# A change to a kernel

A Trainium2 kernel in raw Bass. Each change is traced through the code before it is run; then its result is given, and at the end why.

## The inputs

The reference program's inputs, by name, type and shape:

~~~text
x: float32 [3125, 128]
src: int32 [103125]
dst: int32 [103125]
edge_attr_16: float32 [103125, 16]
edge_weight: float32 [103125]
L0_gnn_W_enc: float32 [128, 128]
L0_gnn_b_enc: float32 [128]
L0_gnn_bn_gamma: float32 [128]
L0_gnn_bn_beta: float32 [128]
L0_gnn_bn_mean: float32 [128]
L0_gnn_bn_var: float32 [128]
L0_gnn_W1: float32 [128, 128]
L0_gnn_b1: float32 [128]
L0_gnn_W2: float32 [128, 128]
L0_gnn_b2: float32 [128]
L1_gnn_W_neigh: float32 [128, 128]
L1_gnn_W_self: float32 [128, 128]
L1_gnn_b_self: float32 [128]
L2_gnn_weights: float32 [5, 128, 128]
L2_gnn_biases: float32 [5, 128]
L2_gnn_edge_ws: float32 [5, 128, 16]
L2_gnn_edge_bs: float32 [5, 128]
L3_gnn_W: float32 [128, 128]
L3_gnn_edge_w: float32 [16, 128]
L3_gnn_b: float32 [128]
~~~

## The kernel

This version passes the check below. Parts that the changes do not touch are left out, as marked.

~~~python
from contextlib import ExitStack
import concourse.bass as bass
from concourse import mybir
import numpy as np
F32 = mybir.dt.float32
BF16 = mybir.dt.bfloat16
FP8 = mybir.dt.float8e4
I32 = mybir.dt.int32
ALU = mybir.AluOpType
ACT = mybir.ActivationFunctionType
AX = mybir.AxisListType
P = 128
N = 3125
NT = -(-N // P)
NP = NT * P
# ... lines 16 to 32 left out
U = 8
NU = -(-ET // U)
ELU = E - (NU - 1) * U * P
WIN = 76
# ... lines 37 to 42 left out
WOFF = 22
CH = 4
CHUNKS = [(c, min(CH, NT - c)) for c in range(0, NT, CH)]
# ... lines 46 to 57 left out
DUMP = NP
# ... lines 59 to 86 left out
def quick_program(nc, a, out, verdict, sems):
    with ExitStack() as ctx:
# ... lines 89 to 96 left out
        ident, ones, iota = (const[:, i * P:(i + 1) * P] for i in range(3))
        A8 = sb("A8", [P, NT, NP], FP8)
        X = sb("X", [P, NT, P])
# ... lines 100 to 104 left out
        big = sb("big", [P, 4 * NT * P])
# ... lines 106 to 115 left out
        vec = sb("vec", [P, 9])
# ... lines 117 to 134 left out
        past = work[0:NU, 3 * NT * P:3 * NT * P + 3 * NP // 2].bitcast(BF16).rearrange("p (b n) -> p b n", b=3)
        WRAW = big[:, 3800:4056].rearrange("p (b f) -> p b f", b=2)
        EWR = big[:, 4056:4136].rearrange("p (l k) -> p l k", l=5)
        enc_t = big[:, 9000:9000 + 2 * CH * P].rearrange("p (b n) -> p b n", b=2)
        less = big[0:NU, 5050:5050 + U * P]
        next_i = big[0:NU, 6200:6201].bitcast(I32)
        src_row = big[0:NU, 12400:12400 + P].bitcast(BF16).rearrange("u (k c) -> u k c", k=2)
        high_i = big[0:NU, 12540:12540 + P].bitcast(I32)
        pos_i = big[0:NU, 1000:1000 + 2 * U * P].bitcast(I32).rearrange("p (a c) -> p a c", a=2)
        pos_f = T[0:NU, 0:2 * U, :].rearrange("p (a g) c -> p a (g c)", a=2)
        dst_u = pos_f[:, 1, :]
        base = dis_e
        iota_low16 = big[:, 7700:7700 + CG * P // 2].bitcast(BF16).rearrange("p (l c) -> p l c", c=CG)
        iota_pair16 = big[:, 8724:8724 + CG * NT].bitcast(BF16).rearrange("p (j c) -> p j c", c=CG)
        low_odd = big[:, 9200:9200 + CG * P // 2].bitcast(BF16).rearrange("p (l c) -> p l c", c=CG)
        low_even = hot_low[:, :, :].rearrange("p b (l c) -> p (b l) c", c=CG)
        pair_low = [low_even, low_odd]
        pair_high = [hot_high[:, b, :, :].rearrange("p a x -> p (a x)").rearrange("p (j c) -> p j c", c=CG) for b in range(2)]
        low_row = big[0:NU, 3100:3100 + U * P // 2].bitcast(BF16)
        low_in = big[:, 0:4 * U * P // 2].bitcast(BF16).rearrange("p (r c) -> p r c", r=4)
        most = big[:, 2048:2048 + NP // 2].bitcast(BF16)
        high_e = big[:, 3648:3648 + NU * U // 2].bitcast(BF16)
        picked = big[:, 4060:4060 + 2 * U * NT].rearrange("p (c j) -> p c j", j=NT)
        flat = T3[:, :, :, :].rearrange("p a b c -> p (a b c)")[:, 0:5 * 2 * PAIRS * SLOTS].rearrange(
            "p (k j s) -> p k j s", k=5, j=2 * PAIRS)
        wlists = T3[:, :, :, :].rearrange("p a b c -> p (a b c)")[:, 0:5 * COLS].rearrange("p (k m) -> p k m", k=5)
        t3_rest = T3[:, :, :, :].rearrange("p a b c -> p (a b c)")[:, 5 * COLS:]
        n_low = CA_WEIGHT * COLS // CB
        minus_low = t3_rest[:, 0:2 * n_low].bitcast(F32)
        squares = t3_rest[:, 2 * n_low:2 * n_low + CA_WEIGHT * P]
        lists = big[:, 0:5 * COLS // 2].bitcast(BF16).rearrange("p (k m) -> p k m", k=5)
        zero_i = big[0:3, 4200:4200 + 6 * SLOTS].bitcast(I32)
        bias = big[0:1, 11800:11800 + 4 * P].rearrange("p (r f) -> p r f", r=4)
        sq_row = big[0:1, 4500:4500 + NP]
        scratch = big[:, 7700:7700 + NP].bitcast(BF16).rearrange("p (b n) -> p b n", b=2)
        AW = big[:, :].rearrange("p (b j c) -> p b j c", b=4, j=NT)
        T3B = big[:, NP:NP + 3 * NT * P // 2].bitcast(BF16).rearrange("p (j k f) -> p j k f", j=NT, k=3)
        AUG = big[0:KA, 0:NP]
        ea_u = big[:, NP:NP + 3 * P].rearrange("p (b t k) -> p b t k", b=3, t=U)
        ea_two = big[:, 8000:8000 + 3 * 2 * P].rearrange("p (b t k) -> p b t k", b=3, t=2 * U)
        eas = big[:, 8768:8768 + 2 * 2 * U * ROW].rearrange("p (b t k) -> p b t k", b=2, t=2 * U)
        eas_parts = big[:, 11300:11300 + 3 * 2 * U * ROW].bitcast(BF16).rearrange("p (b t n k) -> p b t n k", b=2, t=2 * U, n=3)
        hot_two = [h[:, 0:2 * U * WIN].rearrange("p (t w) -> p t w", t=2 * U) for h in (
            hot_low[:, :, :].rearrange("p b x -> p (b x)"), hot_high[:, :, :, :].rearrange("p b a x -> p (b a x)"))]
        hot_d = big[:, NP + 900:NP + 900 + 3 * U * WIN].rearrange("p (b t w) -> p b t w", b=3, t=U)
# ... lines 180 to 191 stand in the diff
        roots_d = nc.dram_tensor("quick_roots", [3, NP], F32).ap()
        table_d = nc.dram_tensor("quick_table", [NP, P], F32).ap()
        wlist_d = nc.dram_tensor("quick_wlist", [P, 5, COLS], BF16).ap()
        two_d = nc.dram_tensor("quick_two", [2, NU * P], BF16).ap()
        loaded = sem("loaded")
        filled = sem("filled")
        pads_in = sem("pads_in")
        table_in = sem("table_in")
        const_in = sem("const_in")
        dst_in = sem("dst_in")
        src_in = sem("src_in")
        set_up = sem("set_up")
        (ZEROS, X_TAIL, ROWS_READY, BN, LOW_ROW, IDENT, WEIGHTS, CHECKED, ROOTS, LISTS, TABLE, SCALES, EDGE_SCALES, NORMS,
         ONES_2) = range(1, 16)
        pos_ready = sem("pos_ready")
        pos_turned = sem("pos_turned")
        turned_taken = sem("turned_taken")
        past_ready = sem("past_ready")
        past_used = sem("past_used")
        w_turned = sem("w_turned")
        enc_ready = sem("enc_ready")
        back_ready = sem("back_ready")
        back_taken = sem("back_taken")
        root_asked = sem("root_asked")
        root_done = sem("root_done")
        dve_done = sem("dve_done")
        lists_in = [sem(f"lists_in{r}") for r in range(len(LIST_TILES))]
        flat_ready = sem("flat_ready")
        turn_ready = sem("turn_ready")
        turn_taken = sem("turn_taken")
        wl_out = sem("wl_out")
        wl_in = sem("wl_in")
        lows_ready = sem("lows_ready")
        squared = sem("squared")
        low_ready = sem("low_ready")
        high_ready = sem("high_ready")
        hot_ready = sem("hot_ready")
        hot_used = sem("hot_used")
        grp_free = sem("grp_free")
        adj_ready = sem("adj_ready")
        pair_hot = sem("pair_hot")
        pair_used = sem("pair_used")
        pair_free = sem("pair_free")
# ... lines 235 to 262 left out
        aug_rows = sem("aug_rows")
# ... lines 264 to 324 left out
        def _(sp):
# ... lines 326 to 349 left out
            load(base[:, :], a["c_base"].broadcast_to([P, NU * U]), src_in)
            sp.wait_ge(set_up, X_TAIL)
            load(X[:, 0:NT - 1, :], a["x"][0:(NT - 1) * P, :].rearrange("(j p) f -> p j f", p=P))
            load(X[0:NLAST, NT - 1, :], a["x"][(NT - 1) * P:N, :])
# ... lines 354 to 356 left out
            load(W[:, 9, :], a["L3_gnn_W"])
            load(WRAW[:, 0, :], a["L1_gnn_W_neigh"])
            load(WRAW[:, 1, :], a["L1_gnn_W_self"])
            load(EWR[:, :, :], a["L2_gnn_edge_ws"].rearrange("l d e -> d l e"))
            load(WEDGE[EK:EK + 1, :, :], a["L2_gnn_edge_bs"].rearrange("(o l) d -> o l d", o=1))
            load(WEDGE[KA - 2:KA - 1, :, :], a["L2_gnn_biases"].rearrange("(o l) d -> o l d", o=1))
            load(WEDGE[KA - 1:KA, :, :], a["L2_gnn_edge_bs"].rearrange("(o l) d -> o l d", o=1))
            for i, n in enumerate(("L0_gnn_b_enc", "L0_gnn_b1", "L0_gnn_b2", "L1_gnn_b_self")):
                load(bias[:, i, :], a[n].rearrange("(o d) -> o d", o=1))
            for i, n in enumerate(("L0_gnn_bn_gamma", "L0_gnn_bn_beta", "L0_gnn_bn_mean", "L0_gnn_bn_var", "L0_gnn_b_enc")):
                load(vec[:, i:i + 1], a[n].rearrange("(d o) -> d o", o=1), slow=True)
            sp.wait_ge(set_up, LOW_ROW)
            sp.dma_start(low_d.rearrange("o (u c) -> (o u) c", u=NU), low_row).then_inc(low_row_out, 16)
            sp.dma_start(two_d.rearrange("k (u c) -> u k c", u=NU), src_row).then_inc(low_row_out, 16)
            sp.wait_ge(set_up, ROOTS)
            for k in (1, 2):
                sp.dma_start(WEDGE[k * ROW:(k + 1) * ROW, :, :], WEDGE[0:ROW, :, :]).then_inc(aug_rows, 16)
            sp.dma_start(roots_d[0:1, :].rearrange("o (j p) -> p (o j)", p=P), deg[:, SQ, :],
                         allow_slow_non_contiguous=True).then_inc(sq_in, 16)
            sp.wait_ge(sq_in, 16)
            sp.wait_ge(turn_taken, 10)
            sp.dma_start(sq_row, roots_d[0:1, :]).then_inc(sq_in, 16)
            sp.dma_start(wlist_d[:, :, :], lists[:, :, :]).then_inc(wl_out, 16)
            def low_load(u, r):
                sp.dma_start(low_in[:, r, :], low_d[0:1, bass.ds(u * (U * P), U * P)].broadcast_to([P, U * P])
                             ).then_inc(low_got[r], 16)
            sp.wait_ge(low_row_out, 32)
            sp.wait_ge(wl_out, 16)
            sp.wait_ge(set_up, LISTS)
            for r in range(4):
                low_load(r, r)
            with sp.Fori(0, NU // 4 - 1) as i:
                for r in range(4):
                    sp.wait_ge(low_made, i * 4 + (r + 1))
                    low_load(i * 4 + (r + 4), r)
            sp.wait_ge(low_made, NU - 4)
            low_load(NU - 1, 0)
            sp.wait_ge(set_up, SCALES)
            sp.dma_start(roots_d[1:2, :].rearrange("o (j p) -> p (o j)", p=P), deg[:, SQ2, :],
                         allow_slow_non_contiguous=True).then_inc(row_in, 16)
            sp.dma_start(roots_d[2:3, :].rearrange("o (j p) -> p (o j)", p=P), deg[:, DIS2, :],
                         allow_slow_non_contiguous=True).then_inc(row_in, 16)
            sp.wait_ge(p_ready, first_item["gcn2"] + item_count["gcn2"])
            sp.dma_start(wlists[:, :, :], wlist_d[:, :, :]).then_inc(wl_in, 16)
# ... lines 401 to 407 stand in the diff
                sp.dma_start(ea_u[:, r, :, :], ea_d[bass.ds(u * (U * P), U * P), :].rearrange(
                    "(p t) k -> p t k", p=P)).then_inc(ea_in[r], 16)
            def triples(lo, hi):
                with sp.Fori(lo, hi) as i:
                    for r in range(3):
                        unit(i * 3 + r, r, i * 3 + (r + 1 + NS))
            def store(c, w):
                whole = w if c + w < NT else w - 1
                if whole:
                    sp.dma_start(out[c * P:(c + whole) * P, :].rearrange("(j p) f -> p j f", p=P),
                                 X[:, c:c + whole, :]).then_inc(stored, 16)
                if whole < w:
                    sp.dma_start(out[(NT - 1) * P:N, :], X[0:NLAST, NT - 1, :]).then_inc(stored, 16)
            def step_load(at, r3, taken):
                sp.wait_ge(ea_taken, taken)
                sp.dma_start(ea_two[:, r3, :, :].rearrange("p (v t) k -> p v (t k)", v=2),
                             ea_d[bass.ds(at * (2 * U * P), 2 * U * P), :].rearrange("(v p t) k -> p v (t k)", v=2, p=P)
                             ).then_inc(ea_in[r3], 16)
            with sp.Fori(0, NS // 3 - 1) as i:
                for r in range(3):
                    step_load(i * 3 + r, r, i * 3 + (r + 1))
            for s in range(NS // 3 * 3 - 3, NS - 1):
                step_load(s, s % 3, s + 1)
            sp.wait_ge(ea_taken, NS)
            first, full, r3 = (NU - 1) * U * P, ELU // U, (NS - 1) % 3
            sp.dma_start(ea_two[0:full, r3, 0:U, :], ea_d[first:first + full * U, :].rearrange(
                "(p t) k -> p t k", t=U)).then_inc(ea_in[r3], 16)
            sp.dma_start(ea_two[full:full + 1, r3, 0:ELU - full * U, :], ea_d[first + full * U:E, :].rearrange(
                "(p t) k -> p t k", p=1)).then_inc(ea_in[r3], 16)
            sp.wait_ge(ewb_zero, 1)
            for t in range(U):
                sp.dma_start(EWB[t * EK:(t + 1) * EK, t, :], a["L3_gnn_edge_w"]).then_inc(ewb_zero, 16)
            for m, k in enumerate(table_items):
                if m == len(table_items) - 1:
                    sp.wait_ge(p_ready, final[-1] + 1)
                    sp.dma_start(src_two, two_d[:, :]).then_inc(two_in, 16)
                c, w = items[k][1:3]
                sp.wait_ge(*z_taken(k))
                sp.dma_start(table_d[c * P:(c + w) * P, :].rearrange("(j p) f -> p j f", p=P),
                             T[:, c:c + w, :]).then_inc(xw_out, 16)
            sp.wait_ge(ea_taken, NS + 3)
            triples(0, 5 * 2)
            for b in range(2, 6):
                triples(5 * b, 5 * b + 5)
# ... lines 452 to 467 left out
        def wide(ap, n):
            return ap.unsqueeze(2).broadcast_to([ap.shape[0], ap.shape[1], n])
        def windows():
            step, over = USTEP * UB, WIN - USTEP
            copies, adds = [], []
            for b in range(-(-NU // UB)):
                lo = over if b else WOFF
                hi = min(step + over, NP - (step * b - WOFF))
                copies.append((b, lo, hi, step * b - WOFF + lo))
# ... lines 477 to 505 left out
        def _(v):
            n = [0]
            def link(ins, wait=True):
                n[0] += 1
                ins.then_inc(dve_done, 1)
                if wait:
                    v.wait_ge(dve_done, n[0])
            tt, ts = v.tensor_tensor, v.tensor_scalar
# ... lines 514 to 524 left out
            link(v.memset(X[:, NT - 1, :], 0.0))
# ... lines 526 to 528 left out
            link(tt(iota_n.rearrange("p (j c) -> p j c", j=NT), iota.unsqueeze(1).broadcast_to([P, NT, P]),
                    wide(tile_base, P), ALU.add), False)
            link(ts(node_id[:, :], tile_base, own_row, None, ALU.add), False)
# ... lines 532 to 534 left out
            for i in range(BLOCKS):
# ... lines 536 to 538 left out
                ts(past[:, i % 3, :], iota_n[0:NU, :], pos_f[:, 1, last:last + 1], None, ALU.is_gt).then_inc(past_ready, 1)
# ... lines 540 to 546 left out
            link(ts(vec[:, 5:6], vec[:, 3:4], EPS, None, ALU.add))
# ... lines 548 to 560 left out
            link(v.reciprocal(vec[:, 7:8], vec[:, 6:7]))
            link(tt(vec[:, 7:8], vec[:, 7:8], vec[:, 0:1], ALU.mult))
            link(tt(vec[:, 8:9], vec[:, 7:8], vec[:, 2:3], ALU.mult))
            link(tt(vec[:, 8:9], vec[:, 1:2], vec[:, 8:9], ALU.subtract))
            v.sem_inc(set_up, 1)
            link(ts(high_i, pos_i[:, 0, :].rearrange("u (p t) -> u t p", t=U)[:, HT, :], 32 * P - P, None, ALU.bitwise_and))
            link(v.tensor_copy(src_row[:, 1, :], high_i), False)
            link(ts(pos_i[:, 0, :], pos_i[:, 0, :], P - 1, None, ALU.bitwise_and))
# ... lines 569 to 571 left out
            link(v.tensor_copy(iota_b[:, :], iota), False)
# ... lines 573 to 583 left out
            link(v.tensor_reduce(flags[0:NU, 0:1], less[:, :], AX.X, ALU.max), False)
            link(ts(unit_at[:, 1:2], own_row, float(USTEP), float(-WOFF), ALU.mult, ALU.add))
            link(ts(unit_at[:, 2:3], unit_at[:, 1:2], float(WIN), None, ALU.add))
# ... lines 587 to 590 left out
            def in_list(c, w):
                sl = slice(c, c + w)
                link(tt(M1[:, sl, :], RAW[:, sl, 4 * SLOTS:6 * SLOTS], wide(node_id[:, sl], P), ALU.is_equal))
                link(v.tensor_reduce(deg[:, DEG_IN, sl], M1[:, sl, :], AX.X, ALU.add), False)
            def list_of(c, w):
                sl = slice(c, c + w)
                one, two = M2[:, sl, 0:SLOTS], M2[:, sl, SLOTS:2 * SLOTS]
                link(v.scalar_tensor_tensor(out=M2[:, sl, :], in0=RAW[:, sl, 0:2 * SLOTS], scalar=1.0, in1=M1[:, sl, :],
                                            op0=ALU.add, op1=ALU.mult))
                link(tt(one, one, two, ALU.add))
                link(ts(two.bitcast(I32), one, -1.0, None, ALU.add))
                link(ts(one.bitcast(I32), two.bitcast(I32), P - 1, None, ALU.bitwise_and))
                link(v.tensor_copy(flat[:, 0, sl, :], one.bitcast(I32)))
                link(ts(one.bitcast(I32), two.bitcast(I32), 7, None, ALU.arith_shift_right))
                link(v.tensor_copy(flat[:, 1, sl, :], one.bitcast(I32)))
                link(tt(M2[:, sl, :], RAW_W[:, sl, :], M1[:, sl, :], ALU.mult))
                link(tt(one, one, two, ALU.add))
                link(v.tensor_copy(flat[:, 2, sl, :], one))
                link(tt(two, one, flat[:, 2, sl, :], ALU.subtract))
                link(v.tensor_copy(flat[:, 3, sl, :], two))
                link(tt(flat[:, 4, sl, :], two, flat[:, 3, sl, :], ALU.subtract))
            link(v.memset(flat[:, :, NT, :], 0.0))
            link(v.memset(flat[:, 1, NT, :], -1.0))
            for r, (c, w) in enumerate(LIST_TILES):
                v.wait_ge(lists_in[r], 16 * w)
                in_list(c, w)
                if c + w == NT:
                    v.wait_ge(dve_done, n[0])
                    link(v.tensor_reduce(flags[:, 1:2], deg[:, DEG_IN, :], AX.X, ALU.max), False)
                    link(ts(deg[:, IN1, :], deg[:, DEG_IN, :], 1.0, None, ALU.add))
                    link(v.tensor_copy(root[:, 0, 0:NT], deg[:, IN1, :]))
                    v.sem_inc(root_asked, 1)
                list_of(c, w)
                if c + w in (16, NT):
                    v.sem_inc(flat_ready, 1)
            link(ts(deg[:, INV, :], deg[:, DEG_IN, :], 1.0, None, ALU.max))
            link(v.reciprocal(deg[:, INV, :], deg[:, INV, :]), False)
            link(v.reciprocal(deg[:, DISSQ, :], deg[:, IN1, :]), False)
            v.wait_ge(root_done, 2)
            link(v.tensor_copy(deg[:, SQ, :], root[:, 1, 0:NT]), False)
            link(v.reciprocal(deg[:, DIS, :], root[:, 1, 0:NT]))
            v.sem_inc(set_up, 1)
            v.wait_ge(back_taken, len(CHUNKS))
# ... lines 634 to 640 stand in the diff
                return tt(hot_low[:, b, 0:n_c * P].rearrange("p (c l) -> p c l", c=n_c),
                          iota_b[:, :].unsqueeze(1).broadcast_to([P, n_c, P]),
                          wide(lists[:, 0, bass.ds(m, n_c)], P), ALU.is_equal)
            def high_hot(b, m, lists):
                return tt(hot_high[:, b, 0, :].rearrange("p (c j) -> p c j", c=CB),
                          iota_b[:, 0:NT].unsqueeze(1).broadcast_to([P, CB, NT]),
                          wide(lists[:, 1, bass.ds(m, CB)], NT), ALU.is_equal)
            A8_words = A8[:, :, :].rearrange("p j n -> p (j n)").bitcast(I32).rearrange("p (j n) -> p j n", j=NT)
            link(v.memset(A8_words[:, :, ((NT - 1) * P + CLAST) // 4:], 0))
            link(v.tensor_copy(iota_low16, wide(iota_b[:, :], CG)), False)
            link(v.tensor_copy(iota_pair16, wide(iota_pair, CG)))
            v.wait_ge(turn_taken, 2)
            def pair_hots(b, m):
                def same(k, n):
                    return lists[:, k, bass.ds(m, CG)].unsqueeze(1).broadcast_to([P, n, CG])
                tt(pair_low[b], iota_low16, same(0, P), ALU.is_equal)
                return tt(pair_high[b], iota_pair16, same(1, 2 * NT), ALU.is_equal)
            with v.Fori(0, NGRP // 2) as i:
                for b in range(2):
                    v.wait_ge(pair_used, i * 4 + (2 * b + 1))
                    pair_hots(b, (i * 2 + b) * CG).then_inc(pair_hot, 1)
            v.wait_ge(pair_used, NBAT + 3)
            v.wait_ge(wl_out, 16)
            v.sem_inc(set_up, 1)
            link(ts(dis_e[:, :].bitcast(I32), src_e[:, :], 7, None, ALU.arith_shift_right))
            link(v.tensor_copy(high_e, dis_e[:, :].bitcast(I32)))
            v.wait_ge(pair_free, NBAT + 4)
            for j in range(NT):
                tt(A8[:, j, j * P:(j + 1) * P], A8[:, j, j * P:(j + 1) * P], ident_b[:, :], ALU.add, saturate=False).then_inc(adj_ready, 1)
            def split(st):
                base = SPLITS.index(st) * NSG
                def rest(g):
                    v.wait_ge(hi_ready, base + g + 1)
                    sl = GROUPS[g]
                    tt(T[:, sl, :], T[:, sl, :], T3[:, sl, 0, :], ALU.subtract).then_inc(r_ready, 1)
                def last(g):
                    v.wait_ge(mid_ready, base + g + 1)
                    sl = GROUPS[g]
                    tt(T3[:, sl, 2, :], T[:, sl, :], T3[:, sl, 1, :], ALU.subtract).then_inc(t3_ready, 1)
                for g in range(NSG):
                    rest(g)
                    if g:
                        last(g - 1)
                last(NSG - 1)
            def take(st, scale, tiles=None):
                for k in range(first_item[st], first_item[st] + item_count[st]) if tiles is None else [tiles]:
                    c, w = items[k][1:3]
                    v.wait_ge(z_ready, k + 1)
                    for i in range(w):
                        ins = v.scalar_tensor_tensor(out=X[:, c + i, :], in0=z_bank(k)[:, i * P:(i + 1) * P],
                                                     scalar=deg[:, scale, c + i:c + i + 1], in1=X[:, c + i, :],
                                                     op0=ALU.mult, op1=ALU.add)
# ... lines 693 to 695 left out
            def low_unit(u):
# ... lines 697 to 699 left out
                ts(hot_low[:, u % 2, :], low_in[:, u % 4, :], own_row, None, ALU.is_equal).then_inc(low_made, 1)
            def high_pair(b):
                w = min(2 * U, NU * U - 2 * U * b)
                link(tt(hot_high[:, b % 2, 0:2, :].rearrange("p a (c j) -> p (a c) j", j=NT)[:, 0:w, :],
                        iota_b[:, 0:NT].unsqueeze(1).broadcast_to([P, w, NT]),
# ... lines 705 to 707 left out
            def look_pair(b):
# ... lines 709 to 723 left out
                link(v.tensor_reduce(dis_e[:, 2 * U * b:2 * U * b + w], picked[:, 0:w, :], AX.X, ALU.add))
            def stats_of(c, w):
                for i in range(w):
                    ins = v.bn_stats(stats[:, c + i, :], X[:, c + i, :])
# ... lines 728 to 732 left out
            def deviations():
                v.wait_ge(dve_done, n[0])
                link(ts(root[:, 0, 0:NT], mv[:, :, 1], EPS, None, ALU.add))
# ... lines 736 to 739 left out
            def norm(out_t):
                deviations()
                for j in range(NT):
                    ins = ts(out_t[:, j, :], X[:, j, :], mv[:, j, 0:1], sd[:, 0, j:j + 1], ALU.subtract, ALU.mult)
# ... lines 744 to 762 left out
            link(v.tensor_reduce(flags[:, 8:9], most[:, :], AX.X, ALU.max), False)
            link(v.tensor_reduce(flags[:, 3:4], deg[:, DEG_OUT1, :], AX.X, ALU.max), False)
# ... lines 765 to 780 left out
            def self_add(k):
                c, w = items[k][1:3]
                v.wait_ge(z_ready, k + 1)
                tt(X[:, c:c + w, :], z_bank(k)[:, 0:w * P].rearrange("p (t f) -> p t f", t=w), T[:, c:c + w, :],
                   ALU.add).then_inc(z_free_dve, 1)
            v.wait_ge(wl_in, 16)
            def neigh_batch(b, at, m):
# ... lines 788 to 791 left out
                tt(hot_high[:, b, 1:4, :].rearrange("p k (c j) -> p k c j", c=CB),
                   hot_high[:, b, 0:1, :].rearrange("p k (c j) -> p k c j", c=CB).broadcast_to([P, 3, CB, NT]),
                   wlists[:, 2:5, bass.ds(m, CB)].unsqueeze(3).broadcast_to([P, 3, CB, NT]),
# ... lines 795 to 812 left out
            for to, scale in ((t_shift, t_scale), (sd[:, 1, :], sd[:, 0, :])):
                link(v.scalar_tensor_tensor(out=to, in0=mv[:, :, 0], scalar=-1.0, in1=scale, op0=ALU.mult, op1=ALU.mult))
# ... lines 815 to 819 left out
            def step(k, owed):
# ... lines 821 to 828 left out
                tt(hot_two[k % 2][:, 0:n_t, :], iota[:, 0:WIN].unsqueeze(1).broadcast_to([P, n_t, WIN]),
                   wide(rel_e[:, 2 * U * k:2 * U * k + n_t], WIN), ALU.is_equal)
# ... lines 831 to 838 left out
            def bank_taken(b):
                v.wait_ge(unit_used, (min(UB * b + UB, NU) - 1) // 2 + 1 + 2)
                _, lo, hi, node = copies[b]
                link(v.tensor_copy(AUG[0:3 * ROW, node:node + hi - lo], ps[0:3 * ROW, 4 + b % 4, lo:hi]), False)
                for _, lo, hi, node in adds[b - 1:b] if b else []:
                    link(tt(AUG[0:3 * ROW, node:node + hi - lo], AUG[0:3 * ROW, node:node + hi - lo],
                            ps[0:3 * ROW, 4 + b % 4, lo:hi], ALU.add), False)
# ... lines 846 to 855 left out
            def chunk_last(l, m):
                c, w = CHUNKS[m]
                v.wait_ge(mid_ready, chunk_base(l) + m + 1)
                to = parts_of(f"edge{l}")
                tt(to[:, c:c + w, 2, :], T[:, c:c + w, :], to[:, c:c + w, 1, :], ALU.subtract).then_inc(t3_ready, 1)
# ... lines 861 to 877 left out
            v.wait_ge(aug_rows, 64)
            link(v.memset(EWB[:, :, :], 0.0))
            v.sem_inc(ewb_zero, 1)
            for l in range(2, 5):
                for m in range(len(CHUNKS)):
                    chunk_rest(l, m)
                    if m:
                        chunk_last(l, m - 1)
                chunk_last(l, len(CHUNKS) - 1)
            def norm_tiles(c, w):
                v.wait_ge(dve_done, n[0])
                link(ts(root[:, 0, 0:w], mv[:, c:c + w, 1], EPS, None, ALU.add))
                v.sem_inc(root_asked, 1)
                roots[0] += 1
                v.wait_ge(root_done, roots[0])
                link(v.reciprocal(sd[:, 0, c:c + w], root[:, 1, 0:w]))
                for j in range(c, c + w):
                    ins = ts(X[:, j, :], X[:, j, :], mv[:, j, 0:1], sd[:, 0, j:j + 1], ALU.subtract, ALU.mult)
                link(ins)
            v.wait_ge(x_scaled, NT)
            for m, (c, w) in enumerate(CHUNKS):
                take("edge4", DIS2, final[m])
                norm_tiles(c, w)
                v.sem_inc(x_ready, 1)
            link(ts(flags[:, 5:6], flags[:, 1:2], float(SLOTS), None, ALU.is_gt))
            link(ts(flags[:, 3:4], flags[:, 3:4], 256.0, None, ALU.is_gt))
            link(ts(flags[:, 8:9], flags[:, 8:9], 15.0, None, ALU.is_gt))
            link(v.memset(flags[:, 1:2], 0.0))
            link(v.tensor_reduce(sd[:, 1, 0:1], flags[:, :], AX.X, ALU.max))
            v.sem_inc(flag_go, 1)
            link(v.memset(ones_2, 1.0))
            v.sem_inc(set_up, 1)
            for r in range(3):
                v.tensor_copy(idx[:, r, :], src_e[:, r * U:(r + 1) * U]).then_inc(idx_ready, 1)
            def hot_src_of(r, k):
                v.wait_ge(src_spread, k)
                for j in range(0, NT, GT):
                    ins = tt(hot_src[:, r, j:j + GT, :], ps[:, 5, 0:P].unsqueeze(1).broadcast_to([P, GT, P]),
                             wide(node_id[:, j:j + GT], P), ALU.is_equal)
                ins.then_inc(hot_src_ready, 1)
            def table_rest(m):
                c, w = CHUNKS[m]
                v.wait_ge(hi_ready, chunk_base(5) + m + 1)
                tt(T[:, c:c + w, :], T[:, c:c + w, :], T3[:, c:c + w, 0, :], ALU.subtract).then_inc(r_ready, 1)
            def table_last(m):
# ... lines 923 to 928 stand in the diff
            for m in range(len(CHUNKS)):
                table_rest(m)
            for m in range(len(CHUNKS)):
                table_last(m)
            v.wait_ge(flag_mm, 1)
# ... lines 934 to 941 stand in the diff
                windows_of_unit(u, r).then_inc(hotd_ready, 1)
                if ahead:
                    v.wait_ge(tile_summed, k)
                    hot_src_of((r + 2) % 3, k + 2)
                v.wait_ge(rows_got[r], got_n)
                if more:
                    v.tensor_copy(idx[:, r, :], src_e[:, bass.ds((u + 3) * U, U)]).then_inc(idx_ready, 1)
                for h in range(2):
                    v.wait_ge(e_ready, k2 + h)
                    if h:
                        v.wait_ge(tile_in, k)
                    sl = G[:, r, 4 * h:4 * h + 4, :]
                    tt(sl, sl, ps[:, 7, :].rearrange("p (t f) -> p t f", t=4), ALU.mult).then_inc(msg_ready, 1)
                    if h == 0:
                        v.sem_inc(ea_taken, 1)
            def triples(lo, hi):
                with v.Fori(lo, hi) as i:
                    for r in range(3):
                        product_unit(i * 3 + r, r, i * 3 + (r + 1), i * 6 + (2 * r + 1), i * (16 * HT) + 16 * HT)
            def last_units(lo, hi):
                for u in range(lo, hi):
                    product_unit(u, u % 3, u + 1, 2 * u + 1, 16 * HT * (u // 3 + 1), ahead=u + 2 < NU, more=u + 3 < NU)
# ... lines 964 to 970 stand in the diff
                v.sem_inc(sum_taken, 1)
            def finish(ms):
                for m in ms:
                    c, w = CHUNKS[m]
                    v.wait_ge(sum_done, m + 1)
                    link(tt(X[:, c:c + w, :], X[:, c:c + w, :],
                            ps[:, 2 + m // 6, 0:w * P].rearrange("p (t f) -> p t f", t=w), ALU.add))
                    stats_of(c, w)
                c = CHUNKS[ms[0]][0]
                norm_tiles(c, sum(CHUNKS[m][1] for m in ms))
                v.sem_inc(out_ready, 1)
            triples(0, 6)
            windows_out(0)
            triples(6, 11)
            windows_out(1)
            for b in range(2, 6):
                triples(5 * b + 1, 5 * b + 3)
                finish([b - 2])
                triples(5 * b + 3, 5 * b + 6)
                windows_out(b)
            triples(31, 32)
            last_units(96, 99)
            finish([4])
            last_units(99, NU)
            windows_out(6)
            finish([5, 6])
        @block.scalar
        def _(act):
            def root_of():
                roots[0] += 1
                act.wait_ge(root_asked, roots[0])
                act.activation(root[:, 1, :], root[:, 0, :], ACT.Sqrt).then_inc(root_done, 1)
            def move(k):
                act.wait_ge(p_ready, k + 1)
                if before(k) is not None:
                    act.wait_ge(z_ready, before(k) + 1)
                w = items[k][2] * P
                act.copy(PTc[:, slot[k], 0:w], p_bank(k)[:, 0:w]).then_inc(pt_ready, 1)
            def take(k):
                st, c, w, _ = items[k]
                act.wait_ge(z_ready, k + 1)
                scale = {"gcn1": DISSQ}.get(st, DIS2SQ)
                if st == "enc":
                    if place[k] >= 2:
                        act.wait_ge(back_ready, place[k] - 1)
                    to = enc_t[:, slot[k], 0:w * P]
                    act.activation(to, z_bank(k)[:, 0:w * P], ACT.Relu, bias=vec[:, 4:5]).then_inc(z_free_act, 1)
                    act.wait_ge(*z_taken(k))
                    act.activation(to, to, ACT.Identity, scale=vec[:, 7:8], bias=vec[:, 8:9]).then_inc(enc_ready, 1)
# ... lines 1020 to 1060 left out
            act.activation(vec[:, 6:7], vec[:, 5:6], ACT.Sqrt).then_inc(root_done, 1)
# ... lines 1062 to 1078 left out
            for m in range(10):
# ... lines 1080 to 1084 left out
                to = lists[:, k, half * 8 * P:half * 8 * P + w]
                act.copy(to, psb[:, 4 + m % 4, 0:w]).then_inc(turn_taken, 1)
            def from_group(g, out_a, out_b):
                for h, to in enumerate((out_a, out_b)):
                    ins = act.copy(to, ps[:, 4 + 2 * g + h, 0:CG * NT].rearrange("p (c j) -> p j c", c=CG))
# ... lines 1090 to 1169 left out
            for j in range(NT):
                ins = act.activation(T[:, j, :], X[:, j, :], ACT.Identity, scale=t_scale[:, j:j + 1], bias=t_shift[:, j:j + 1])
# ... lines 1172 to 1203 left out
            def state(j):
                act.activation(X[:, j, :], X[:, j, :], ACT.Identity, scale=sd[:, 0, j:j + 1],
# ... lines 1206 to 1256 left out
            def triples(lo, hi):
                with act.Fori(lo, hi) as i:
# ... lines 1259 to 1273 left out
        def _(pe):
# ... lines 1275 to 1306 left out
            def product(k):
# ... lines 1308 to 1311 left out
                if st == "edge0":
                    pe.wait_ge(aug_rows, 64)
# ... lines 1314 to 1321 left out
                for i in range(w):
                    to = z_bank(k)[:, i * P:(i + 1) * P]
                    nodes = slice((c + i) * P, (c + i + 1) * P)
                    if st == "self":
                        mm(to, ones[0:1, :], bias[:, 3, :], start=i == 0, stop=False, skip_group_check=True)
                    elif st in ("gcn1", "gcn2"):
                        mm(to, sq_row[:, nodes], bias[:, wi, :], start=i == 0, stop=False, skip_group_check=True)
                    elif not alone:
                        mm(to, AUG[:, nodes], WEDGE[:, wi - 4, :], start=i == 0, stop=False,
# ... lines 1331 to 1354 left out
            def aug_unit(u):
# ... lines 1356 to 1361 left out
                for t in range(half * U, half * U + U):
                    ins = mm(ps[0:3 * ROW, 4 + b % 4, at:at + WIN], eas_parts[:, k % 2, t, :, :].rearrange("p n k -> p (n k)"),
# ... lines 1364 to 1405 left out
            for k in range(len(CHUNKS)):
                turn(k, X)
# ... lines 1408 to 1536 left out
            for k in last_layer:
                if items[k][0] == "edge4":
                    spread(k, owed=owed if k == last_layer[0] else None)
                else:
                    pe.wait_ge(x_ready, 4 + place[k])
                    turn(k, X)
# ... lines 1543 to 1572 left out
            def product_unit(b, col, r, u, i):
# ... lines 1574 to 1598 left out
                for t in range(U):
                    if t == 4:
                        pe.wait_ge(msg_ready, u * 2 + 3)
                    ins = mm(ps[:, b % 2, bass.ds(col, WIN)], G[:, r, t, :], hot_d[:, r, t, :],
                             start=False, stop=False, skip_group_check=True)
                ins.then_inc(gathered_used, 1)
            def triples(b, lo, hi):
                with pe.Fori(lo, hi) as i:
                    for r in range(3):
                        product_unit(b, i * (3 * USTEP) + r * USTEP, r, i * 3 + (b * UB + r), i)
            def sums_turned(m):
                c, w = CHUNKS[m]
                for i in range(w):
                    ins = pe.transpose(ps[:, 2 + m // 6, i * P:(i + 1) * P], sum_t[:, (c + i) * P:(c + i + 1) * P], ident)
# ... lines 1613 to 1631 left out
def steps():
    out = [("turn", "X", "PT"), ("dense", 0)]
    for st, kind, scale, loop in ((1, NONE, "dis", True), (2, NONE, "dis", True)):
        out += [("sum", kind, scale, loop), ("turn", "AG", "PT"), ("dense", st)]
    out += [("turn", "X", "XT"), ("sum", WEIGHT, "inv", False), ("turn", "AG", "PT")]
# ... lines 1637 to 1639 left out
    out += [("turn", "X", "PT"), ("dense", 9), ("sum", PROD, None, False), ("final",)]
# ... lines 1641 to 1654 left out
def general_program(nc, a, out, verdict, sems):
    with ExitStack() as ctx:
# ... lines 1657 to 1661 left out
        ident, ones, iota, tril = (const[:, i * P:(i + 1) * P] for i in range(4))
        dump_row = const[:, 4 * P:4 * P + 1]
        sels = sb("sels", [PK, 4, P])
        X = sb("X", [P, NT, P])
# ... lines 1666 to 1668 left out
        PT = sb("PT", [P, NP])
        XT = sb("XT", [P, NP])
        AUG = sb("AUG", [P, NP])
# ... lines 1672 to 1694 left out
        before = sb("before", [P, P])
# ... lines 1696 to 1713 left out
        table = nc.dram_tensor("table", [NP, P], F32).ap()
        sums = nc.dram_tensor("sums", [NP + P, P], F32).ap()
# ... lines 1716 to 1778 left out
        def _(sp):
            with sp.If(wanted(sp) == 1):
# ... lines 1781 to 1797 left out
                for i, n in enumerate(("L0_gnn_bn_gamma", "L0_gnn_bn_beta", "L0_gnn_bn_mean", "L0_gnn_bn_var", "L3_gnn_b")):
                    load(rows[:, i, :], a[n].rearrange("(o d) -> o d", o=1).broadcast_to([P, P]))
                sp.wait_ge(dve_done, 8)
                load(X[:, 0:NT - 1, :], a["x"][0:(NT - 1) * P, :].rearrange("(j p) f -> p j f", p=P))
                load(X[0:NLAST, NT - 1, :], a["x"][(NT - 1) * P:N, :])
# ... lines 1803 to 1810 left out
                for s in order:
                    if s[0] == "sum":
# ... lines 1813 to 1816 left out
                        sp.dma_start(sums.rearrange("(j p) f -> p j f", p=P),
                                     zeros[:, :].unsqueeze(1).broadcast_to([P, NT + 1, P])).then_inc(zeroed, 16)
# ... lines 1819 to 1822 left out
                        sp.dma_start(AG[:, :, :], sums[0:NP, :].rearrange("(j p) f -> p j f", p=P)).then_inc(summed, 16)
# ... lines 1824 to 1831 left out
        def _(pool):
            with pool.If(wanted(pool) == 1):
                pool.sem_inc(tile_through, 1)
                k = 0
                for s in order:
                    if s[0] != "sum":
                        continue
                    with pool.Fori(0, ET) as t:
# ... lines 1840 to 1848 left out
                        pool.indirect_dma_start(
                            out=sums[:, :], out_offset=bass.IndirectOffsetOnAxis(ap=row_col[:, 0:1], axis=0),
                            in_=joined[:, :], in_offset=None, compute_op=ALU.add).then_inc(scatter_done[k], 16)
# ... lines 1852 to 1857 left out
        def _(v):
            with v.If(wanted(v) == 1):
                n = [0]
                def link(ins, wait=True):
                    n[0] += 1
                    ins.then_inc(dve_done, 1)
                    if wait:
                        v.wait_ge(dve_done, n[0])
                link(v.memset(X[:, NT - 1, :], 0.0), False)
# ... lines 1867 to 1874 left out
                link(v.tensor_copy(iota_b[:, :], iota))
                link(v.tensor_copy(dst_f[:, :], dst_i[:, :]))
                def histogram(which, slot, base):
# ... lines 1878 to 1881 left out
                    with v.Fori(0, ET // 2) as t2:
                        for b in range(2):
                            t = t2 * 2 + b
                            v.wait_ge(hot_used, t + (base + 1))
                            v.tensor_tensor(hot_low[:, b, :], iota_b[:, :],
                                            low[:, bass.ds(t, 1)].broadcast_to([P, P]), ALU.is_equal)
                            v.tensor_tensor(hot_high[:, b, 0:NT], iota_b[:, 0:NT],
                                            high[:, bass.ds(t, 1)].broadcast_to([P, NT]), ALU.is_equal).then_inc(hot_ready, 1)
# ... lines 1890 to 1896 left out
                link(v.tensor_scalar(deg[:, 2:4, :], deg[:, 0:2, :], 1.0, None, ALU.add))
                link(v.tensor_scalar(bn[:, 0, :], rows[:, 3, :], EPS, None, ALU.add), False)
# ... lines 1899 to 1915 left out
                def each_node(kind):
                    return deg[:, scale_of(kind), :].unsqueeze(2).broadcast_to([P, NT, P])
                def norm(k0, out):
                    for g in range(NG):
                        v.wait_ge(z_ready, k0 + g + 1)
                        sl = slice(g * GT, (g + 1) * GT)
                        link(v.tensor_tensor(Y[:, sl, :], region(k0 + g).rearrange("p (t f) -> p t f", t=GT),
                                             X[:, sl, :], ALU.add))
                        v.sem_inc(z_free_dve, 1)
                    norm_rows(out)
                def norm_rows(out):
# ... lines 1927 to 1934 left out
                    link(v.tensor_scalar(sd[:, 0, :], mv[:, :, 1], EPS, None, ALU.add))
# ... lines 1936 to 1947 left out
                for s in order:
                    if s[0] == "turn":
                        z_k += NG
                    elif s[0] == "dense":
                        if s[1] in LN_STAGES:
                            if k:
                                v.wait_ge(table_done, 16 * k)
                            norm(z_k, X)
                            if s[1] == 2:
                                link(v.tensor_copy(T[:, :, :], X[:, :, :]))
                                v.sem_inc(t_ready, 1)
                            elif s[1] == 3:
                                link(v.tensor_tensor(T[:, :, :], X[:, :, :], each_node("dis2"), ALU.mult))
                                v.sem_inc(t_ready, 1)
                        else:
                            v.wait_ge(z_free_act, free_count(z_k + NG - 1))
                            if s[1] == 0:
                                link(v.tensor_tensor(T[:, :, :], T[:, :, :], bn[:, 2:3, :].broadcast_to([P, NT, P]), ALU.mult))
                                link(v.tensor_tensor(T[:, :, :], T[:, :, :], bn[:, 3:4, :].broadcast_to([P, NT, P]), ALU.add))
# ... lines 1967 to 1969 left out
                    elif s[0] == "sum":
# ... lines 1971 to 1978 left out
                        with v.Fori(0, ET) as t:
# ... lines 1980 to 1993 left out
                            v.tensor_tensor_reduce(before[:, :], same[:, :], tril, 1.0, 0.0, ALU.mult, ALU.add,
# ... lines 1995 to 2003 left out
                            v.tensor_tensor(row_col[:, :], to_dump[:, :], row_f[:, :], ALU.add).then_inc(dve_done, 1)
# ... lines 2005 to 2016 left out
                        if kind == ATTR:
                            link(v.tensor_tensor(AG[:, :, EK:EK + 1], AG[:, :, EK:EK + 1], T[:, :, 0:1], ALU.add))
                        elif s[3]:
                            link(v.tensor_tensor(AG[:, :, :], AG[:, :, :], T[:, :, :], ALU.add))
                        link(v.tensor_tensor(AG[:, :, :], AG[:, :, :], each_node(s[2]), ALU.mult))
                        v.sem_inc(ag_ready, 1)
                    elif s[0] == "final":
                        link(v.tensor_tensor(AG[:, :, :], AG[:, :, :], rows[:, 4:5, :].broadcast_to([P, NT, P]), ALU.add))
                        link(v.tensor_tensor(Y[:, :, :], AG[:, :, :], X[:, :, :], ALU.add))
# ... lines 2026 to 2028 left out
        def _(act):
            with act.If(wanted(act) == 1):
# ... lines 2031 to 2034 left out
                for s in order:
                    if s[0] == "turn":
                        to = {"PT": PT, "XT": XT, "AUG": AUG}[s[2]]
                        for g in range(NG):
                            act.wait_ge(z_ready, z_k + g + 1)
                            act.copy(to[:, g * GT * P:(g + 1) * GT * P], region(z_k + g)).then_inc(z_free_act, 1)
# ... lines 2041 to 2067 left out
        def _(pe):
            with pe.If(wanted(pe) == 1):
# ... lines 2070 to 2089 left out
                for s in order:
                    if s[0] == "turn":
                        src = {"X": X, "AG": AG}[s[1]]
# ... lines 2093 to 2104 left out
                    elif s[0] == "dense":
# ... lines 2106 to 2109 left out
                        for g in range(NG):
                            pe.wait_ge(z_free[fills[z_k + g - 2]], free_count(z_k + g - 2))
                            for i in range(GT):
                                c = slice((g * GT + i) * P, (g * GT + i + 1) * P)
                                to = tile(z_k + g, i)
                                ins = pe.matmul(to, PT[:, c], W[:, st, :], start=True, stop=(st == 9))
                                if st == 3:
                                    pe.matmul(to, XT[:, c], W[:, 10, :], start=False, stop=False)
                                if st >= 4 and st < 9:
                                    pe.matmul(to, AUG[0:EK + 1, c], WEDGE[:, st - 4, :], start=False, stop=False)
                                if st < 9:
                                    ins = pe.matmul(to, ones[0:1, :], bias[0:1, st, :], start=False, stop=True)
# ... lines 2122 to 2156 left out
~~~

## The check

Each version is built for the chip and then run in the instruction-level simulator with its race detector on. The run must end, and the outputs must be finite and agree with the reference within bounds. A version can fail by a data race, a semaphore race, a deadlock, NaN or inf, wrong values, a read of memory that it has not written, or a refusal by the build. The simulator fills memory that was never written with NaN and refuses most reads of bytes that still belong to an earlier tile.

## Change 1, to the kernel above

~~~diff
--- before.py
+++ after.py
@@ -180,12 +180,13 @@
         G = big[:, 2 * NP:2 * NP + 3 * U * P].rearrange("p (b t f) -> p b t f", b=3, t=U)
         EWB = big[:, 3 * NP:3 * NP + U * P].rearrange("p (t f) -> p t f", t=U)
         ea_t = big[:, 3 * NP + U * P:3 * NP + (U + 3) * P].rearrange("p (b c) -> p b c", b=3)
-        b3_row = big[:, 3 * NP + 1500:3 * NP + 1500 + P]
+        b3 = vec[:, 0:1]
         sum_t = T[:, :, :].rearrange("p j f -> p (j f)")
         hot_src = work[:, 0:3 * NT * P // 2].bitcast(BF16).rearrange("p (b j e) -> p b j e", b=3, j=NT)
         src_two = work[0:2, 4800:4800 + NU * P // 2].bitcast(BF16)
         ones_2 = work[0:2, 4900 + NU * P // 2:4900 + (NU + 1) * P // 2].bitcast(BF16)
         ps = ctx.enter_context(nc.psum_tensor("quick_ps", [P, 8, 512], F32))
+        iota_ps = ps[:, 4, 0:WIN]
         psb = ps[:, :, :].rearrange("p b c -> p (b c)").bitcast(BF16).rearrange("p (b c) -> p b c", b=8)
         rows_d = nc.dram_tensor("quick_rows", [ROWS, 6 * SLOTS], I32).ap()
         low_d = nc.dram_tensor("quick_low", [1, NU * U * P], BF16).ap()
@@ -401,7 +402,7 @@
             sp.wait_ge(p_ready, first_item["neigh"] + item_count["neigh"])
             sp.wait_ge(row_in, 32)
             sp.dma_start(AUG[KA - 2:KA, :], roots_d[1:3, :]).then_inc(aug_rows, 16)
-            sp.dma_start(b3_row, a["L3_gnn_b"].rearrange("(o d) -> o d", o=1).broadcast_to([P, P])).then_inc(aug_rows, 16)
+            sp.dma_start(b3, a["L3_gnn_b"].rearrange("(d o) -> d o", o=1)).then_inc(aug_rows, 16)
             ea_d = a["edge_attr_16"]
             def unit(u, r, taken):
                 sp.wait_ge(ea_taken, taken)
@@ -634,7 +635,7 @@
             link(tt(T[:, :, :], T[:, :, :], wide(deg[:, DIS, :], P), ALU.mult))
             v.sem_inc(x_ready, 1)
             def window_of(to, u):
-                return tt(to, iota[:, 0:WIN].unsqueeze(1).broadcast_to([P, U, WIN]),
+                return tt(to, iota_ps.unsqueeze(1).broadcast_to([P, U, WIN]),
                           wide(rel_e[:, bass.ds(u * U, U)], WIN), ALU.is_equal)
             copies, adds = windows()
             def low_hot(b, m, lists, n_c):
@@ -923,6 +924,7 @@
                 c, w = CHUNKS[m]
                 v.wait_ge(mid_ready, chunk_base(5) + m + 1)
                 tt(T3[:, c:c + w, 2, :], T[:, c:c + w, :], T3[:, c:c + w, 1, :], ALU.subtract).then_inc(t3_ready, 1)
+            link(v.tensor_copy(iota_ps, iota[:, 0:WIN]))
             for u in range(2):
                 hot_src_of(u, u + 1)
             v.wait_ge(xw_out, 16 * len(CHUNKS))
@@ -934,8 +936,6 @@
             link(ts(verdict[0:1, 0:1], ps[0:1, 6, 0:1], 0.0, None, ALU.is_gt))
             v.sem_inc(flag_ready, 1)
             v.wait_ge(pt_ready, NI)
-            for c, w in CHUNKS:
-                link(tt(X[:, c:c + w, :], X[:, c:c + w, :], b3_row.unsqueeze(1).broadcast_to([P, w, P]), ALU.add), False)
             v.sem_inc(msg_ready, 1)
             def product_unit(u, r, k, k2, got_n, ahead=True, more=True):
                 v.wait_ge(gathered_used, k)
@@ -964,7 +964,7 @@
             def windows_out(b):
                 v.wait_ge(gathered_used, min(UB * b + UB, NU) + 3)
                 _, lo, hi, node = copies[b]
-                link(v.tensor_copy(sum_t[:, node:node + hi - lo], ps[:, b % 2, lo:hi]), False)
+                link(ts(sum_t[:, node:node + hi - lo], ps[:, b % 2, lo:hi], b3, None, ALU.add), False)
                 for _, lo, hi, node in adds[b - 1:b] if b else []:
                     link(tt(sum_t[:, node:node + hi - lo], sum_t[:, node:node + hi - lo], ps[:, b % 2, lo:hi], ALU.add), False)
                 v.wait_ge(dve_done, n[0])
~~~

### Trace

1. The diff, in order:
   - `b3_row`, a [P, P] view of `big`, becomes `b3 = vec[:, 0:1]`.
   - `iota_ps = ps[:, 4, 0:WIN]` names 76 fp32 columns of PSUM bank 4.
   - The sync DMA now loads `L3_gnn_b` as a column, still adding 16 to `aug_rows`.
   - `window_of` reads `iota_ps`.
   - A linked `tensor_copy`, placed after the definition of `table_last`, fills `iota_ps`.
   - The seven chunk adds of `b3_row` into X go.
   - `windows_out` adds `b3` while copying out of bank `b % 2`.

2. Does the load overwrite a live gamma? `vec[:, 0:1]` is read by `link(tt(vec[:, 7:8], vec[:, 7:8], vec[:, 0:1], ALU.mult))`, and this precedes the `sem_inc` after the `vec[:, 8:9]` chain. The encoder's ScalarE activation uses columns 4, 7 and 8. The DMA is issued after `p_ready` covers all of `neigh`, several stages behind the encoder output. That read is finished by then, and so is the first load of column 0. No later printed line reads column 0 as gamma.

3. Who orders the new bytes before `windows_out`? `aug_rows` gets 16 for each of k = 1, 2, then 16 for AUG and 16 for `b3`: 64. VectorE executes `v.wait_ge(aug_rows, 64)` before zeroing EWB, long before `windows_out(0)`. The Trainium skill's DMA page says the full increment means the data landed. Partial counts cannot sum to 64 without all four transfers. Closed.

4. Is the DMA form accepted? The source is 128 contiguous floats viewed as [128, 1]; the destination is one word in each partition, row pitch 9. The earlier loads of the same shape pass `slow=True`, and the strided `roots_d` transfers pass `allow_slow_non_contiguous=True`; the new call passes neither. The last dimension has count 1 and step 1, unlike `roots_d`, whose last dimension steps P. The body of `load` and the builder's test are left out, so whether a single-element row needs the flag stays open. This is a real build risk.

5. Does the bias move keep the values? `sum_t` is [feature, node]: `sums_turned` transposes it into node rows. The old add used b3[f] along the free dimension of X; the new one uses b3[p] with p the feature, which matches. Count per node: block 0 copies bank columns WOFF = 22 up to step + over, giving nodes 0 to step + over - 22. Block 1 starts at lo = over, node step - 22 + over, exactly where block 0 stopped. A middle block repeats this, and the last is cut by `NP - (step * b - WOFF)`. The overlap goes through `adds`, which carry no bias. Each node receives the bias once. The sum reaches X in `finish`, after which stats are taken, as before.

6. Are the new operands legal? `ts(sum_t, ps, b3, None, ALU.add)` has one PSUM tensor and an fp32 SBUF pointer scalar. `window_of` takes one PSUM tensor and `rel_e` from SBUF. The PSUM page permits one PSUM tensor input, and the fp32 write is 4-byte.

7. Is `iota_ps` written before its reads? The link waits for `dve_done`, then later `windows_of_unit` calls run. `step` uses `iota` directly, not `window_of`. The definition of `windows_of_unit` is left out; its printed call is in `product_unit`, after the copy.

8. Does anything else write bank 4 then? Earlier users include turns (`4 + m % 4`), `from_group` and `bank_taken` (`4 + b % 4`). `table_last` waits for the last `mid_ready`, which follows the split of a T already taken from its z bank, so the table products are past once its last call has waited; the copy into `iota_ps` runs before these calls. Final phase, printed: windows in 0 and 1, transposed sums in 2 and 3, source spread in 5, flag in 6, edge product in 7. Bank 4 is not named. The banks for the edge-attribute turn and the tile sum are left out; a PE access to bank 4 would collide. No printed line shows one.

9. Does the removed block drop a wait? Its links used `False`; `v.wait_ge(pt_ready, NI)` and the `msg_ready` increment stay. `n` counts links as built, so fewer links lower both sides. `finish` reads X last written by linked `norm_tiles`.

10. The printed lines close ordering, coverage and operand rules. The riskiest new access is the standing `iota_ps` in bank 4; the printed bank map leaves it free, and the linked copy orders its first read. The missing slow flag is the main alternative, as a build refusal. The forecast is a narrow pass.

Verdict before the run: it passes the check (chance of passing: 56 in 100).

### Result

The version passed the check. It also gave the right result on a Trainium2 chip.

## Why change 1 passed

A near version failed with a data race:

~~~text
PsumBankConflict: PSUM bank conflict (core 0): PE WRITE(quick_ps) and the earlier DVE WRITE(quick_ps) both use PSUM bank 5, partitions 0-31, and nothing orders them: the earlier instruction is DVE instruction #1986 and engine PE is only synchronized with DVE instructions through #1982.
Prior Instruction I-3988 : DVE TensorCopy out=[dt.float32@quick_ps_set+2688:[[4096, 128], [1, 76]]] in=[dt.float32@quick_const_set+256:[[460, 128], [1, 76]]]  update:S[quick_dve_done]++1
[cut]
~~~

From that version to this one:

~~~diff
--- before.py
+++ after.py
@@ -187,5 +187,5 @@
         ones_2 = work[0:2, 4900 + NU * P // 2:4900 + (NU + 1) * P // 2].bitcast(BF16)
         ps = ctx.enter_context(nc.psum_tensor("quick_ps", [P, 8, 512], F32))
-        iota_ps = ps[:, 5, P:P + WIN]
+        iota_ps = ps[:, 4, 0:WIN]
         psb = ps[:, :, :].rearrange("p b c -> p (b c)").bitcast(BF16).rearrange("p (b c) -> p b c", b=8)
         rows_d = nc.dram_tensor("quick_rows", [ROWS, 6 * SLOTS], I32).ap()
~~~

The place most easily broken is the bank that holds the index row. `link(v.tensor_copy(iota_ps, iota[:, 0:WIN]))` stands directly before the `hot_src_of` calls, which read `ps[:, 5, 0:P]` after `src_spread`. The source row for these calls is spread by the PE into bank 5.

With `iota_ps = ps[:, 5, P:P + WIN]` the copy wrote columns 128 to 203 of that bank. The message's offset 2688 is 5 * 512 + 128. The PE had been synchronized with DVE only through #1982, and the copy is #1986. The columns are disjoint from 0 to 127, yet the bank is the same. The message states this rule, and the Trainium skill's PSUM page says the same: a bank and quadrant collide whatever the address. The colliding PE write is likely the source spread, which goes into bank 5; its issuing line is left out.

`iota_ps = ps[:, 4, 0:WIN]` puts the row in a bank that no printed line of the last phase uses: windows in 0 and 1, turned sums in 2 and 3, spread in 5, flag in 6, edge product in 7. The wait in `link` orders the copy before the window reads. The bias loaded into `vec[:, 0:1]` is covered by `v.wait_ge(aug_rows, 64)`.

The trace in hindsight. The forecast was right. Step 8 decided it: it listed the banks and put the source spread in 5 and `iota_ps` in the free bank 4. It did not ask about the neighbouring copy and spread sharing a bank, which is what the near version met.

Step 8 is false in "a PE access to bank 4 would collide": only an access that nothing orders with the DVE accesses conflicts. Its claim that the table products are past, and the bank 4 map, rest partly on left-out lines, as does step 7 on `windows_of_unit`.

The counts hold: 2 * 16 + 16 + 16 = 64, seven chunks, and each node copied once. The result settles the doubt of step 4 over the missing slow flag, and that of step 8 over bank 4.

To carry over. When a constant is moved into PSUM, check its whole bank, not its columns, against every access by another engine that nothing orders with the filling copy and the later reads. A disjoint column range in a bank the PE still writes does not help without an ordering wait.
